# A change to a kernel

A Trainium2 kernel in Tile for eight cores. Each change is traced through the code before it is run; then its result is given, and at the end why.

## The inputs

From the reference program:

~~~python
kernel_name = 'mk_sandwich_d1_jaxref_r8_29403e'
_drawn_inputs = setup_float32
def setup_float32(seed: int=0):
    np.random.seed(seed)
    _w = jnp.asarray
    def _L0_attn_setup():
        import jax, jax.numpy as jnp
        import numpy as np
        import math
        B, L, D, H = (32, 64, 512, 32)
        HD = D // H
        key = jax.random.key(0)
        ks = jax.random.split(key, 9)
        s = 1.0 / math.sqrt(D)
        return {'x': jax.random.normal(ks[0], (B, L, D), jnp.float32), 'Wq': jax.random.normal(ks[1], (D, D), jnp.float32) * s, 'bq': jax.random.normal(ks[2], (D,), jnp.float32) * s, 'Wk': jax.random.normal(ks[3], (D, D), jnp.float32) * s, 'bk': jax.random.normal(ks[4], (D,), jnp.float32) * s, 'Wv': jax.random.normal(ks[5], (D, D), jnp.float32) * s, 'bv': jax.random.normal(ks[6], (D,), jnp.float32) * s, 'Wo': jax.random.normal(ks[7], (D, D), jnp.float32) * s, 'bo': jax.random.normal(ks[8], (D,), jnp.float32) * s}
    _L0_attn_in = _L0_attn_setup()
    def _L0_ffn_setup():
        import jax, jax.numpy as jnp
        import numpy as np
        THRESH_FACTOR = 0.7
        def _bitlinear(x, w, scale):
            w_abs = jnp.abs(w)
            thr = jnp.mean(w_abs) * THRESH_FACTOR
            wq = jnp.sign(w) * (w_abs > thr).astype(w.dtype)
            w_scaled = wq * scale
            return jnp.einsum('bsd,od->bso', x, w_scaled)
        key = jax.random.key(0)
        k1, k2, k3, k4 = jax.random.split(key, 4)
        dim, hidden = (512, 2048)
        x = jax.random.normal(k1, (2, 256, dim), dtype=jnp.float32)
        gate_w = jax.random.normal(k2, (hidden, dim), dtype=jnp.float32) / np.sqrt(dim)
        up_w = jax.random.normal(k3, (hidden, dim), dtype=jnp.float32) / np.sqrt(dim)
        down_w = jax.random.normal(k4, (dim, hidden), dtype=jnp.float32) / np.sqrt(hidden)
        return {'x': x, 'gate_w': gate_w, 'gate_scale': jnp.ones((hidden, 1), jnp.float32), 'up_w': up_w, 'up_scale': jnp.ones((hidden, 1), jnp.float32), 'down_w': down_w, 'down_scale': jnp.ones((dim, 1), jnp.float32)}
    _L0_ffn_in = _L0_ffn_setup()
    _d = {'L0_attn_x': _L0_attn_in['x'], 'L0_attn_Wq': _L0_attn_in['Wq'], 'L0_attn_bq': _L0_attn_in['bq'], 'L0_attn_Wk': _L0_attn_in['Wk'], 'L0_attn_bk': _L0_attn_in['bk'], 'L0_attn_Wv': _L0_attn_in['Wv'], 'L0_attn_bv': _L0_attn_in['bv'], 'L0_attn_Wo': _L0_attn_in['Wo'], 'L0_attn_bo': _L0_attn_in['bo'], 'L0_ffn_gate_w': _L0_ffn_in['gate_w'], 'L0_ffn_gate_scale': _L0_ffn_in['gate_scale'], 'L0_ffn_up_w': _L0_ffn_in['up_w'], 'L0_ffn_up_scale': _L0_ffn_in['up_scale'], 'L0_ffn_down_w': _L0_ffn_in['down_w'], 'L0_ffn_down_scale': _L0_ffn_in['down_scale']}
    _x0 = _d['L0_attn_x']
    _d['L0_attn_x'] = jax.random.normal(jax.random.fold_in(jax.random.key(0), 1), (2, 512, 512), dtype=_x0.dtype)
    del _x0
    return _d
def setup_float32(seed=0):
    import zlib
    import numpy as np
    out = dict(_drawn_inputs(seed))
    spreads = {'L0_ffn_gate_scale': (1.0, 0.2),
     'L0_ffn_up_scale': (1.0, 0.2),
     'L0_ffn_down_scale': (1.0, 0.2)}
    factors = {}
    for name, (base, spread) in spreads.items():
        noise = np.random.default_rng([zlib.crc32(name.encode()), seed]).standard_normal(out[name].shape)
        drawn = base * np.exp(spread * noise) if base else spread * noise
        out[name] = jnp.asarray(drawn.astype(out[name].dtype))
    for name, factor in factors.items():
        out[name] = (out[name] * factor).astype(out[name].dtype)
    return out
def setup_inputs():
    return {k: jnp.asarray(v).astype(jnp.bfloat16) for k, v in setup_float32(0).items()}
~~~

## The kernel

This version passes the check below.

~~~python
import concourse.bass as bass
from concourse import mybir
BF = mybir.dt.bfloat16
F32 = mybir.dt.float32
I32 = mybir.dt.int32
ET = mybir.EngineType
ALU = mybir.AluOpType
ACTF = mybir.ActivationFunctionType
AX = mybir.AxisListType
RG = [list(range(8))]
ALL = ("core_a", "core_b", "hbm")
HG = ("core_b", "hbm")
BIG = -1.0e30
SAFE = 75.0
def input_shard_spec():
    return {
        "L0_attn_x": (None, ALL, None),
        "L0_attn_Wq": (HG, None), "L0_attn_bq": (HG,),
        "L0_attn_Wk": (HG, None), "L0_attn_bk": (HG,),
        "L0_attn_Wv": (HG, None), "L0_attn_bv": (HG,),
        "L0_attn_Wo": (ALL, None),
        "L0_ffn_gate_w": (ALL, None),
        "L0_ffn_up_w": (ALL, None), "L0_ffn_up_scale": (ALL, None),
        "L0_ffn_down_w": (None, ALL),
    }
def kernel(tc, ins, outs):
    nc = tc.nc
    out = outs[0]
    V, A, T, G, S = nc.vector, nc.scalar, nc.tensor, nc.gpsimd, nc.sync
    with (
        tc.sbuf_pool(name="const", bufs=1) as cp,
        tc.sbuf_pool(name="sb", bufs=1) as sb,
        tc.sbuf_pool(name="work", bufs=2) as wk,
        tc.psum_pool(name="ps_s", bufs=2) as ps_s,
        tc.psum_pool(name="ps_o", bufs=1) as ps_o,
        tc.psum_pool(name="ps_m", bufs=2) as ps_m,
    ):
        man = tc.manual_schedule(engines={ET.Pool, ET.SP, ET.PE, ET.Activation, ET.DVE})
        man.__enter__()
        x = sb.tile([128, 512], BF, name="x")
        S.dma_start(out=x[:], in_=ins["L0_attn_x"].rearrange("b t d -> (b t) d"))
        A.preload_act_table_set("natural_log_exp_and_others")
        wqkv = sb.tile([128, 3, 512], BF, name="wqkv")
        for i, n in enumerate(("Wk", "Wq", "Wv")):
            S.dma_start(out=wqkv[:, i, :], in_=ins["L0_attn_" + n][:, :])
        gw = sb.tile([128, 2, 512], BF, name="gw")
        S.dma_start(out=gw[:], in_=ins["L0_ffn_gate_w"].rearrange("(t p) d -> p t d", p=128))
        uw = sb.tile([128, 2, 512], BF, name="uw")
        S.dma_start(out=uw[:], in_=ins["L0_ffn_up_w"].rearrange("(t p) d -> p t d", p=128))
        dw = sb.tile([128, 4, 256], BF, name="dw")
        S.dma_start(out=dw[:], in_=ins["L0_ffn_down_w"].rearrange("(t p) d -> p t d", p=128))
        vecs = cp.tile([128, 1], BF, name="vecs")
        with nc.allow_non_contiguous_dma("small vector"):
            S.dma_start(out=vecs[:, 0:1], in_=ins["L0_attn_bq"].rearrange("(p o) -> p o", o=1))
        bvr = cp.tile([1, 128], BF, name="bvr")
        S.dma_start(out=bvr[:], in_=ins["L0_attn_bv"].rearrange("(o d) -> o d", o=1))
        wo = sb.tile([64, 512], BF, name="wo")
        S.dma_start(out=wo[:], in_=ins["L0_attn_Wo"][:, :])
        gsr = cp.tile([16, 128], BF, name="gsr")
        S.dma_start(out=gsr[:], in_=ins["L0_ffn_gate_scale"].rearrange("(r p) o -> r (p o)", p=128))
        usb = cp.tile([128, 2], BF, name="usb")
        with nc.allow_non_contiguous_dma("small vector"):
            S.dma_start(out=usb[:], in_=ins["L0_ffn_up_scale"].rearrange("(t p) o -> p (t o)", p=128))
        scd = cp.tile([128, 512], BF, name="scd")
        S.dma_start(out=scd[:], in_=ins["L0_ffn_down_scale"].rearrange("h o -> (o h)").partition_broadcast(128))
        bor = cp.tile([1, 512], BF, name="bor")
        S.dma_start(out=bor[:], in_=ins["L0_attn_bo"].rearrange("(o d) -> o d", o=1))
        xh = []
        for h in range(2):
            t = sb.tile([64, 512], BF, name="xh%d" % h)
            for b in range(2):
                S.dma_start(out=t[32 * b:32 * b + 32, :], in_=ins["L0_attn_x"][b, 32 * h:32 * h + 32, :])
            xh.append(t)
        idn = cp.tile([128, 128], BF, name="idn")
        G.memset(idn[:], 1.0)
        G.affine_select(out=idn[:], in_=idn[:], compare_op=ALU.is_equal, fill=0.0, base=0,
                        pattern=[[-1, 128]], channel_multiplier=1)
        maskq = cp.tile([128, 128], BF, name="maskq")
        G.memset(maskq[:], 0.0)
        G.affine_select(out=maskq[:], in_=maskq[:], compare_op=ALU.is_ge, fill=BIG, base=0,
                        pattern=[[-1, 128]], channel_multiplier=1)
        maskk = cp.tile([128, 128], BF, name="maskk")
        G.memset(maskk[:], 0.0)
        G.affine_select(out=maskk[:], in_=maskk[:], compare_op=ALU.is_ge, fill=BIG, base=0,
                        pattern=[[1, 128]], channel_multiplier=-1)
        epst = cp.tile([128, 1], F32, name="epst")
        V.memset(epst[:], 1e-5)
        nhalf = cp.tile([128, 1], F32, name="nhalf")
        V.memset(nhalf[:], -0.5)
        onesf = cp.tile([128, 128], F32, name="onesf")
        V.memset(onesf[:], 1.0 / (2048 * 512))
        ones = cp.tile([128, 128], BF, name="ones")
        V.memset(ones[:], 1.0)
        sl = sb.tile([128, 2, 2, 256], BF, name="sl")
        V.memset(sl[:], 0.0)
        dpat = cp.tile([128, 2, 32], BF, name="dpat")
        V.memset(dpat[:], 0.0)
        for a in range(2):
            V.memset(dpat[:, a, 16 * a:16 * a + 16], 1.0)
        vz = sb.tile([128, 4, 4, 2, 32], BF, name="vz")
        V.memset(vz[:], 0.0)
        xg = sb.tile([128, 4, 8, 64], BF, name="xg")
        ms_all = sb.tile([128, 8, 3], F32, name="ms_all")
        og = [sb.tile([128, 8, 32], BF, name="og%d" % h) for h in range(2)]
        wgu = [[sb.tile([128, 8, 4, 128], BF, name="wgu%d%d" % (t, g)) for g in range(2)] for t in range(2)]
        wdn = [sb.tile([128, 8, 512], BF, name="wdn%d" % t) for t in range(2)]
        wot = sb.tile([128, 8, 4, 64], BF, name="wot")
        fin = [sb.tile([64, 8, 512], BF, name="fin%d" % h) for h in range(2)]
        cc_ctx = tc.collective(replica_groups=RG, sems=13,
                               shared_outs=[xg[:], ms_all[:], wot[:]] + [o[:] for o in og] + [f[:] for f in fin]
                               + [w[:] for r in wgu for w in r] + [w[:] for w in wdn])
        cc = cc_ctx.__enter__()
        sem = list(cc.sems)
        def gather(dst, src):
            n = dst
            nd = len(src.shape) - 1
            ax = " ".join("abc"[:nd])
            s = sem.pop()
            if nd > 1:
                dst = dst.rearrange("p r %s -> p r (%s)" % (ax, ax))
                src = src.rearrange("p %s -> p (%s)" % (ax, ax))
            cc.remote_dma_broadcast_einops(dst, src, remote_sem=s, repeat="R p f -> S p R f")
            cc.wait_inc(s, 16, acquire=[n])
        dm = cp.tile([128, 2, 8, 64], BF, name="dm")
        G.memset(dm[:], 1.0)
        for h in range(2):
            G.affine_select(out=dm[:, h].rearrange("p g (r t) -> p g r t", r=2),
                            in_=dm[:, h].rearrange("p g (r t) -> p g r t", r=2), compare_op=ALU.is_ge, fill=0.0,
                            base=32 * h, pattern=[[0, 8], [64, 2], [1, 32]], channel_multiplier=-1)
        def stats(src, nm):
            st = wk.tile([src.shape[0], 6], F32, name=nm + "st")
            V.bn_stats(out=st[:], in_=src)
            mv = wk.tile([src.shape[0], 2], F32, name=nm + "mv")
            V.bn_aggr(out=mv[:], in_=st[:])
            return mv
        mv = stats(x[:], "l1")
        pm = cp.tile([128, 2], F32, name="pm")
        V.reduce_sum(out=pm[:], in_=idn[:].rearrange("p (j a d) -> p a j d", j=4, a=2), axis=AX.XY)
        pmq = cp.tile([128, 2], F32, name="pmq")
        V.tensor_scalar(out=pmq[:], in0=pm[:], scalar1=0.25, scalar2=None, op0=ALU.mult)
        hself = cp.tile([128, 8], F32, name="hself")
        V.reduce_sum(out=hself[:], in_=idn[:].rearrange("p (h d) -> p h d", h=8), axis=AX.X)
        hsel = cp.tile([128, 8], BF, name="hsel")
        V.tensor_copy(out=hsel[:], in_=hself[:])
        lnv = wk.tile([128, 1], F32, name="lnv")
        A.activation(out=lnv[:], in_=mv[:, 1:2], func=ACTF.Ln, bias=epst[:])
        rs1 = wk.tile([128, 1], F32, name="rs1")
        A.activation(out=rs1[:], in_=lnv[:], func=ACTF.Exp, scale=-0.5)
        xn = sb.tile([128, 512], BF, name="xn")
        V.tensor_scalar(out=xn[:], in0=x[:], scalar1=mv[:, 0:1], scalar2=rs1[:], op0=ALU.subtract, op1=ALU.mult)
        wT = sb.tile([128, 3, 4, 128], BF, name="wT")
        def w_transpose(i, cpy):
            tq = ps_m.tile([128, 4, 128], BF, name="tq", tag="m")
            for k in range(4):
                T.transpose(tq[:, k, :], wqkv[:, i, 128 * k:128 * k + 128], idn[:])
            cpy(out=wT[:, i, :, :], in_=tq[:])
        def warm(n):
            wm = ps_m.tile([128, 512], F32, name="wm", tag="m")
            for _ in range(n):
                T.matmul(wm[:], lhsT=idn[:], rhs=wT[:, 0].rearrange("p k c -> p (k c)"), start=True, stop=True)
        w_transpose(0, A.copy)
        xnt = sb.tile([128, 8, 4, 64], BF, name="xnt")
        tps = [ps_s.tile([128, 3 if i == 0 else 1, 128], BF, name="tp%d" % i, tag="s") for i in range(2)]
        for k in range(4):
            T.transpose(tps[k // 3][:, k % 3, :], xn[:, 128 * k:128 * k + 128], idn[:])
        for b in range(2):
            for i, (cpy, k0, k1) in enumerate(((V.tensor_copy, 0, 3), (A.copy, 3, 4))):
                cpy(out=xnt[:, 4 * b:4 * b + 4, k0:k1, :],
                    in_=tps[i][:, :, 64 * b:64 * b + 64].unsqueeze(1).broadcast_to([128, 4, k1 - k0, 64]))
        s = sem.pop()
        cc.remote_dma_broadcast_einops(xg[:], xnt[:], remote_sem=s, rearrange="R p S k t -> S p k R t")
        cc.wait_inc(s, 16, acquire=[xg[:]])
        msum = sb.tile([128, 3], F32, name="msum")
        for i, w in enumerate((gw, uw)):
            junk = wk.tile([128, 1024], BF, name="junk")
            A.activation(out=junk[:], in_=w[:].rearrange("p a b -> p (a b)"), func=ACTF.Abs,
                         accum_out=msum[:, i:i + 1])
        V.tensor_reduce(out=msum[:, 2:3], in_=dw[:].rearrange("p a b -> p (a b)"), axis=AX.X, op=ALU.add,
                        apply_absolute_value=True)
        gather(ms_all[:], msum[:])
        w_transpose(1, A.copy)
        w_transpose(2, V.tensor_copy)
        raw = [sb.tile([128, 2, 4, 128], BF, name="raw%d" % t) for t in range(3)]
        def raw_gu(t, cpy):
            tr = ps_s.tile([128, 2, 4, 128], BF, name="tr", tag="s")
            for g, w in enumerate((gw, uw)):
                for k in range(4):
                    T.transpose(tr[:, g, k, :], w[:, t, 128 * k:128 * k + 128], idn[:])
            cpy(out=raw[t][:], in_=tr[:])
        raw_gu(0, V.tensor_copy)
        wot_s = sb.tile([128, 4, 64], BF, name="wot_s")
        tw = ps_m.tile([128, 4, 64], BF, name="tw", tag="m")
        for k in range(4):
            T.transpose(tw[:, k, :], wo[:, 128 * k:128 * k + 128], idn[0:64, 0:64])
        raw_gu(1, V.tensor_copy)
        A.copy(out=wot_s[:], in_=tw[:])
        gather(wot[:], wot_s[:])
        trd = ps_m.tile([128, 2, 4, 128], BF, name="trd", tag="m")
        for t in range(2):
            for d in range(4):
                T.transpose(trd[:, t, d, :], dw[:, d, 128 * t:128 * t + 128], idn[:])
        A.copy(out=raw[2][:], in_=trd[:])
        bqf = cp.tile([128, 1], F32, name="bqf")
        V.tensor_copy(out=bqf[:], in_=vecs[:])
        usf = cp.tile([128, 2], F32, name="usf")
        V.tensor_copy(out=usf[:], in_=usb[:])
        pms = ps_s.tile([128, 24], F32, name="pms", tag="s")
        T.matmul(pms[:], lhsT=onesf[:], rhs=ms_all[:].rearrange("p r c -> p (r c)"), start=True, stop=True)
        tg = ps_m.tile([128, 16], BF, name="tg", tag="m")
        T.transpose(tg[:], gsr[:], idn[0:16, 0:16])
        gsc = cp.tile([128, 16], F32, name="gsc")
        A.copy(out=gsc[:], in_=tg[:])
        mean = sb.tile([128, 3], F32, name="mean")
        V.reduce_sum(out=mean[:], in_=pms[:].rearrange("p (r c) -> p c r", r=8), axis=AX.X)
        thr = sb.tile([128, 2, 3], F32, name="thr")
        for s_ in range(2):
            V.tensor_scalar(out=thr[:, s_, :], in0=mean[:], scalar1=(0.7 if s_ == 0 else -0.7), scalar2=None,
                            op0=ALU.mult)
        def ternary_ops(t, i):
            dst = sb.tile([128, 512], BF, name="tern%d%d" % (t, i))
            src = (raw[t][:, i] if i < 2 else raw[2][:, t]).rearrange("p k c -> p (k c)")
            gt = sb.tile([128, 512], BF, name="gt%d%d" % (t, i))
            lt = sb.tile([128, 512], BF, name="lt%d%d" % (t, i))
            hi, lo = thr[:, 0, i:i + 1], thr[:, 1, i:i + 1]
            if i < 2:
                return dst, [
                    lambda: V.tensor_scalar(out=gt[:], in0=src, scalar1=hi, scalar2=None, op0=ALU.is_gt),
                    lambda: V.tensor_scalar(out=lt[:], in0=src, scalar1=lo, scalar2=None, op0=ALU.is_lt),
                    lambda: V.tensor_tensor(out=dst[:], in0=gt[:], in1=lt[:], op=ALU.subtract)]
            us = usf[:, t:t + 1]
            return dst, [
                lambda: V.tensor_scalar(out=gt[:], in0=src, scalar1=hi, scalar2=us, op0=ALU.is_gt, op1=ALU.mult),
                lambda: V.tensor_scalar(out=lt[:], in0=src, scalar1=lo, scalar2=us, op0=ALU.is_lt, op1=ALU.mult),
                lambda: V.tensor_tensor(out=gt[:], in0=gt[:], in1=lt[:], op=ALU.subtract),
                lambda: V.tensor_tensor(out=dst[:], in0=gt[:], in1=scd[:], op=ALU.mult)]
        w_c00, ops = ternary_ops(0, 0)
        for f in ops:
            f()
        qz = sb.tile([128, 2, 512], BF, name="qz")
        qT = sb.tile([128, 512], BF, name="qT")
        kT = sb.tile([128, 512], BF, name="kT")
        sq = sb.tile([128, 2, 512], BF, name="sq")
        pk = [ps_m.tile([128, 256], F32, name="pk%d" % i, tag="m") for i in range(2)]
        pq = [ps_o.tile([128, 256], F32, name="pq%d" % i, tag="po%d" % i) for i in range(2)]
        for i in range(2):
            for k in range(4):
                T.matmul(pk[i][:], lhsT=wT[:, 0, k, :], rhs=xg[:, k, 4 * i:4 * i + 4, :].rearrange("p r t -> p (r t)"),
                         start=(k == 0), stop=(k == 3))
        A.copy(out=kT[:, 0:256], in_=pk[0][:])
        V.tensor_copy(out=kT[:, 256:512], in_=pk[1][:])
        for i in range(2):
            for k in range(4):
                T.matmul(pq[i][:], lhsT=wT[:, 1, k, :],
                         rhs=xg[:, k, :, 32 * i:32 * i + 32], start=(k == 0), stop=(k == 3))
        A.activation(out=qT[:, 0:256], in_=pq[0][:], func=ACTF.Identity, bias=bqf[:])
        V.tensor_scalar(out=qT[:, 256:512], in0=pq[1][:], scalar1=bqf[:], scalar2=None, op0=ALU.add)
        A.activation(out=sq[:, 0, 0:256], in_=pq[0][:], func=ACTF.Square, bias=bqf[:])
        V.tensor_tensor(out=sq[:, 0, 256:512], in0=qT[:, 256:512], in1=qT[:, 256:512], op=ALU.mult)
        V.tensor_tensor(out=sq[:, 1, :], in0=kT[:], in1=kT[:], op=ALU.mult)
        for a in range(2):
            V.tensor_scalar(out=qz[:, a, :], in0=qT[:], scalar1=pmq[:, a:a + 1], scalar2=None, op0=ALU.mult)
        pv = ps_s.tile([128, 4, 128], F32, name="pv", tag="s")
        def v_proj(ts):
            for t in ts:
                for k in range(4):
                    T.matmul(pv[:, t, :], lhsT=xg[:, k, 2 * t:2 * t + 2, :].rearrange("p r t -> p (r t)"),
                             rhs=wT[:, 2, k, :], start=(k == 0), stop=False)
                T.matmul(pv[:, t, :], lhsT=ones[0:1, :], rhs=bvr[:], start=False, stop=True)
        v_proj((0, 1))
        pn = ps_m.tile([128, 2, 4, 8], F32, name="pn", tag="m")
        for i in (0, 1):
            for t in range(4):
                T.matmul(pn[:, i, t, :], lhsT=sq[:, i, 128 * t:128 * t + 128], rhs=hsel[:], start=True, stop=True)
        nmx = sb.tile([128, 2], BF, name="nmx")
        V.tensor_reduce(out=nmx[:], in_=pn[:].rearrange("p i t h -> p i (t h)"), axis=AX.X, op=ALU.max)
        pb = ps_m.tile([1, 2, 128], BF, name="pb", tag="m")
        for i in range(2):
            T.transpose(pb[:, i, :], nmx[:, i:i + 1], idn[:])
        v_proj((2, 3))
        for a in range(2):
            A.copy(out=vz[:, :, :, a, 16 * a:16 * a + 16],
                          in_=pv[:].rearrange("p t (j a d) -> p t j a d", j=4, a=2)[:, :, :, a, :])
        warm(4)
        bmx = sb.tile([1, 2], F32, name="bmx")
        V.tensor_reduce(out=bmx[:], in_=pb[:], axis=AX.X, op=ALU.max)
        flag = sb.tile([1, 1], I32, name="flag")
        V.tensor_scalar(out=flag[:], in0=bmx[:, 0:1], scalar1=bmx[:, 1:2], scalar2=0.98 * 16.0 * SAFE * SAFE,
                        op0=ALU.mult, op1=ALU.is_gt)
        fv = nc.values_load(flag[0:1, 0:1], engines=[ET.PE, ET.Activation, ET.DVE], min_val=0, max_val=1,
                            skip_runtime_bounds_check_because="flag is 0 or 1 by construction")
        slow_sem = tc.alloc_semaphore("slow")
        with tc.If(fv > 0):
            slow_attention(nc, tc, slow_sem, sb, ps_s, ps_o, ps_m, idn, qz, kT, vz, dpat, sl, maskq, maskk)
        def segs(u):
            if u < 2:
                return [(u, 0, 0), (u, 1, 256)]
            return [(a, kb, 256 * a + 128 * (kb - 2)) for a in range(2) for kb in (2, 3)]
        po = [None, None]
        units = [(h, jp, u) for h in range(2) for jp in range(2) for u in range(3)]
        sps, pts = {}, {}
        def s_unit(i):
            h, jp, u = units[i]
            ps = ps_s.tile([128, 2, 512], F32, name="ps", tag="s")
            for (a, kb, o) in segs(u):
                n = 256 - 64 * kb
                for jj in range(2):
                    g = slice(32 * (2 * jp + jj), 32 * (2 * jp + jj) + 32)
                    T.matmul(ps[:, jj, o:o + n], lhsT=kT[g, 128 * kb:128 * kb + 128],
                             rhs=qz[g, a, 256 * h + 64 * kb:256 * h + 256], start=True, stop=True,
                             tile_position=(g.start, 0))
            sps[i] = ps
        def e_unit(i):
            h, jp, u = units[i]
            ps = sps.pop(i)
            pt = wk.tile([128, 2, 512], BF, name="pt", bufs=4)
            if u < 2:
                A.activation(out=pt[:, :, 0:448], in_=ps[:, :, 0:448], func=ACTF.Exp)
                blk = pt[:].rearrange("p j (g c) -> p (j g) c", c=256)[:, :, 0:64]
            else:
                A.activation(out=pt[:].rearrange("p j (g c) -> p j g c", c=256)[:, :, :, 0:192],
                             in_=ps[:].rearrange("p j (g c) -> p j g c", c=256)[:, :, :, 0:192], func=ACTF.Exp)
                blk = pt[:].rearrange("p j (g c) -> p (j g) c", c=128)[:, :, 0:64]
            V.tensor_tensor(out=blk, in0=blk, in1=dm[:, h, 0:blk.shape[1], :], op=ALU.mult)
            pts[i] = pt
        def pv_unit(i):
            h, jp, u = units[i]
            pt = pts.pop(i)
            if jp == 0 and u == 0:
                po[h] = ps_o.tile([128, 2, 256], F32, name="po%d" % h)
                T.matmul(po[h][:].rearrange("p a q -> p (a q)"), lhsT=idn[:],
                         rhs=sl[:, h].rearrange("p a q -> p (a q)"), start=True, stop=False, skip_group_check=True)
            for (a, kb, o) in segs(u):
                n = 256 - 64 * kb
                for jj in range(2):
                    last = (u == 2 and a == 1 and kb == 3)
                    c0 = 64 * jp + 32 * jj
                    c1 = 64 * (1 - jp) + 32 * jj
                    T.matmul(po[h][c0:c0 + 32, 0, 64 * kb:256], lhsT=vz[:, kb, 2 * jp + jj, a, :],
                             rhs=pt[:, jj, o:o + n], start=False, stop=last, tile_position=(0, c0),
                             skip_group_check=True)
                    T.matmul(po[h][c1:c1 + 32, 1, 64 * kb:256], lhsT=dpat[:, a, :],
                             rhs=pt[:, jj, o:o + n], start=False, stop=last, tile_position=(0, c1),
                             skip_group_check=True)
        def normalise(h):
            lnd = wk.tile([128, 256], F32, name="lnd")
            A.activation(out=lnd[:], in_=po[h][:, 1, :], func=ACTF.Ln)
            rec = wk.tile([128, 256], F32, name="rec")
            A.activation(out=rec[:], in_=lnd[:], func=ACTF.Exp, scale=-1.0)
            ot = sb.tile([128, 256], BF, name="ot%d" % h)
            for i in range(2):
                r0, r1 = 64 * i, 64 * (1 - i)
                V.tensor_tensor(out=ot[r0:r0 + 64, :], in0=po[h][r0:r0 + 64, 0, :], in1=rec[r1:r1 + 64, :],
                                op=ALU.mult)
            s = sem.pop()
            cc.remote_dma_broadcast_einops(og[h][:], ot[:].rearrange("p (s t) -> p s t", s=8), remote_sem=s,
                                           rearrange="R p S f -> S p R f")
            cc.wait_inc(s, 16, acquire=[og[h][:]])
        def rstd(mv, nm):
            ve = wk.tile([64, 1], F32, name=nm + "ve")
            V.tensor_scalar(out=ve[:], in0=mv[:, 1:2], scalar1=1e-5, scalar2=None, op0=ALU.add)
            rs = wk.tile([64, 1], F32, name=nm + "rs")
            G.tensor_tensor(out=rs[:], in0=ve[:], in1=nhalf[0:64, :], op=ALU.pow)
            return rs
        def proj_mm(h):
            pp = ps_m.tile([64, 512], F32, name="pp", tag="m")
            for b in range(2):
                T.matmul(pp[32 * b:32 * b + 32, :], lhsT=ones[0:1, 0:32], rhs=bor[:], start=True, stop=False,
                         tile_position=(0, 32 * b), skip_group_check=True)
            for k in range(4):
                for b in range(2):
                    T.matmul(pp[32 * b:32 * b + 32, :], lhsT=og[h][:, 4 * b + k, :], rhs=wot[:, :, k, :],
                             start=False, stop=(k == 3), tile_position=(0, 32 * b), skip_group_check=True)
            return pp
        def ln2(h, pp):
            mv = stats(pp[:], "l2")
            return mv, rstd(mv, "l2")
        def ln2_apply(h, pp, mv, rs):
            x1 = sb.tile([64, 512], F32, name="x1%d" % h)
            V.tensor_scalar(out=x1[:], in0=pp[:], scalar1=mv[:, 0:1], scalar2=rs[:], op0=ALU.subtract, op1=ALU.mult)
            V.tensor_tensor(out=x1[:], in0=x1[:], in1=xh[h][:], op=ALU.add)
            return x1
        def ln3(h, x1):
            mv = stats(x1[:], "l3")
            return mv, rstd(mv, "l3")
        def ln3_apply(h, x1, mv, rs):
            xn2 = sb.tile([64, 512], BF, name="xn2%d" % h)
            V.tensor_scalar(out=xn2[:], in0=x1[:], scalar1=mv[:, 0:1], scalar2=rs[:], op0=ALU.subtract, op1=ALU.mult)
            xT = sb.tile([128, 4, 64], BF, name="xT%d" % h)
            t2 = ps_m.tile([128, 4, 64], BF, name="t2", tag="m")
            for k in range(4):
                T.transpose(t2[:, k, :], xn2[:, 128 * k:128 * k + 128], idn[0:64, 0:64])
            V.tensor_copy(out=xT[:], in_=t2[:])
            return xT
        hid = [sb.tile([128, 16, 64], BF, name="hid%d" % h) for h in range(2)]
        def up_mm(h, xT, u):
            t, q = u // 2, u % 2
            pg = ps_s.tile([128, 2, 512], F32, name="pg", tag="s")
            for g in range(2):
                for i in range(4):
                    for k in range(4):
                        T.matmul(pg[:, g, 64 * i:64 * i + 64], lhsT=wgu[t][g][:, 4 * q + i, k, :],
                                 rhs=xT[:, k, :], start=(k == 0), stop=(k == 3))
            return pg
        def up_act(h, pg, u):
            sg = wk.tile([128, 256], F32, name="sg")
            for i in range(4):
                m = 2 * (4 * (u % 2) + i) + u // 2
                A.activation(out=sg[:, 64 * i:64 * i + 64], in_=pg[:, 0, 64 * i:64 * i + 64], func=ACTF.Silu,
                             scale=gsc[:, m:m + 1])
            V.tensor_tensor(out=hid[h][:, 4 * u:4 * u + 4, :].rearrange("p a b -> p (a b)"),
                            in0=pg[:, 1, 0:256], in1=sg[:], op=ALU.mult)
        def down_mm(h):
            pd = ps_m.tile([128, 512], F32, name="pd", tag="m")
            for u in range(8):
                for t in range(2):
                    T.matmul(pd[64 * t:64 * t + 64, :], lhsT=hid[h][:, 8 * t + u, :], rhs=wdn[t][:, u, :],
                             start=(u == 0), stop=(u == 7), tile_position=(0, 64 * t), skip_group_check=True)
            return pd
        def finish(h, pd, x1):
            ya = wk.tile([64, 512], F32, name="ya")
            A.copy(out=ya[:], in_=pd[64:128, :])
            V.tensor_tensor(out=ya[:], in0=pd[0:64, :], in1=ya[:], op=ALU.add)
            mv = stats(ya[:], "l4")
            rs = rstd(mv, "l4")
            y = wk.tile([64, 512], F32, name="y")
            V.tensor_scalar(out=y[:], in0=ya[:], scalar1=mv[:, 0:1], scalar2=rs[:], op0=ALU.subtract, op1=ALU.mult)
            yo = sb.tile([64, 512], BF, name="yo%d" % h)
            V.tensor_tensor(out=yo[:], in0=y[:], in1=x1[:], op=ALU.add)
            gather(fin[h][:], yo[:])
        s_unit(0)
        s_unit(1)
        gather(wgu[0][0][:].rearrange("p r k c -> p r (k c)"), w_c00[:])
        todo = []
        dst = {}
        for (t, i) in ((0, 1), (1, 0), (1, 1), (0, 2), (1, 2)):
            w, ops = ternary_ops(t, i)
            out_ = (wgu[t][i][:].rearrange("p r k c -> p r (k c)") if i < 2 else wdn[t][:])
            dst[(t, i)] = (out_, w[:])
            todo += ops
        for f in todo[0:3]:
            f()
        todo = todo[3:]
        gather(*dst[(0, 1)])
        for i in range(12):
            e_unit(i)
            if i + 2 < 12:
                s_unit(i + 2)
            if i >= 1:
                pv_unit(i - 1)
            for f in todo[0:2]:
                f()
            todo = todo[2:]
            if i == 1:
                gather(*dst[(1, 0)])
            if i == 7:
                normalise(0)
                gather(*dst[(1, 1)])
            if i < 9:
                warm(1)
            if i == 10:
                pp0 = proj_mm(0)
        pv_unit(11)
        mr = ln2(0, pp0)
        normalise(1)
        gather(*dst[(0, 2)])
        gather(*dst[(1, 2)])
        A.preload_act_table(ACTF.Silu)
        x10 = ln2_apply(0, pp0, *mr)
        mr = ln3(0, x10)
        xT0 = ln3_apply(0, x10, *mr)
        pg = {}
        pg[0] = up_mm(0, xT0, 0)
        pp1 = proj_mm(1)
        mr = ln2(1, pp1)
        pg[1] = up_mm(0, xT0, 1)
        up_act(0, pg[0], 0)
        up_act(0, pg[1], 1)
        pg[2] = up_mm(0, xT0, 2)
        x11 = ln2_apply(1, pp1, *mr)
        mr = ln3(1, x11)
        up_act(0, pg[2], 2)
        pg[3] = up_mm(0, xT0, 3)
        up_act(0, pg[3], 3)
        xT1 = ln3_apply(1, x11, *mr)
        for u in range(2):
            up_act(1, up_mm(1, xT1, u), u)
        pd0 = down_mm(0)
        for u in range(2, 4):
            up_act(1, up_mm(1, xT1, u), u)
        finish(0, pd0, x10)
        finish(1, down_mm(1), x11)
        cc_ctx.__exit__(None, None, None)
        for h in range(2):
            for b in range(2):
                S.dma_start(out=out[b].rearrange("(r h t) f -> h t r f", h=2, t=32)[h],
                            in_=fin[h][32 * b:32 * b + 32, :, :])
        man.__exit__(None, None, None)
def slow_attention(nc, tc, sem, sb, ps_s, ps_o, ps_m, idn, qz, kT, vz, dpat, sl, maskq, maskk):
    V, A, T = nc.vector, nc.scalar, nc.tensor
    qn = sb.tile([128, 2, 512], BF, name="qn")
    kn = sb.tile([128, 2, 512], BF, name="kn")
    vd = sb.tile([128, 4, 4, 2, 64], BF, name="vd")
    e = sb.tile([128, 2], F32, name="e")
    ne = sb.tile([128, 2], F32, name="ne")
    mpad = sb.tile([128, 128], BF, name="mpad")
    spt = sb.tile([128, 2, 2, 512], BF, name="spt")
    rec = sb.tile([128, 512], F32, name="srec")
    ss = [ps_s.tile([128, 2, 512], F32, name="ss%d" % i, tag="s") for i in range(2)]
    tm = ps_m.tile([128, 128], BF, name="tm", tag="m")
    pb = [ps_o.tile([128, 512], F32, name="pslow%d" % jp, tag="po%d" % jp) for jp in range(2)]
    count = [0]
    def step(eng, *fs):
        if count[0]:
            eng.wait_ge(sem, count[0])
        for f in fs:
            last = f()
        last.then_inc(sem, 1)
        count[0] += 1
    done = {}
    with tc.tile_critical(name="slow", done=done):
        for h in range(2):
            step(V, lambda: V.tensor_copy(
                out=qn[:].rearrange("p a (r h t) -> p a r h t", r=8, h=2)[:, :, :, h, :],
                in_=qz[:, :, 256 * h:256 * h + 256].rearrange("p a (r t) -> p a r t", r=8)))
        for a in range(2):
            step(V, lambda: V.reduce_sum(out=e[:, a:a + 1], axis=AX.X,
                                         in_=idn[:].rearrange("p (j c) -> p c j", j=4)[:, 16 - 16 * a, :]))
        step(V, lambda: V.tensor_scalar(out=ne[:], in0=e[:], scalar1=-1.0, scalar2=1.0, op0=ALU.mult, op1=ALU.add))
        for a in range(2):
            step(V, lambda: V.tensor_scalar(out=kn[:, a, :], in0=kT[:], scalar1=ne[:, a:a + 1], scalar2=e[:, a:a + 1],
                                            op0=ALU.mult, op1=ALU.add))
            step(V, lambda: V.tensor_copy(out=vd[:, :, :, a, 0:32], in_=vz[:, :, :, a, :]))
            for kb in range(4):
                step(V, lambda: V.tensor_copy(out=vd[:, kb, :, a, 32:64],
                                              in_=dpat[:, a:a + 1, :].broadcast_to([128, 4, 32])))
        step(V, lambda: V.memset(mpad[:], 0.0))
        for qt in range(4):
            w = 128 * (qt + 1)
            for jp in range(2):
                step(T, *[lambda a=a, jj=jj: T.matmul(
                    ss[jj][:, a, 0:w], lhsT=qn[64 * jp + 32 * jj:64 * jp + 32 * jj + 32, a, 128 * qt:128 * qt + 128],
                    rhs=kT[64 * jp + 32 * jj:64 * jp + 32 * jj + 32, 0:w], start=True, stop=True,
                    tile_position=(64 * jp + 32 * jj, 0)) for a in range(2) for jj in range(2)])
                for jj in range(2):
                    for a in range(2):
                        step(V, lambda: V.tensor_tensor(out=ss[jj][:, a, w - 128:w], in0=ss[jj][:, a, w - 128:w],
                                                        in1=maskq[:], op=ALU.add))
                        c = 32 * (2 * jp + jj) + 16 * (1 - a)
                        step(V, lambda: V.tensor_reduce(out=mpad[:, c:c + 1], in_=ss[jj][:, a, 0:w], axis=AX.X,
                                                        op=ALU.max, negate=True))
            step(T, lambda: T.transpose(tm[:], mpad[:], idn[:]))
            for a in range(2):
                step(V, lambda: V.scalar_tensor_tensor(
                    out=qn[:, a, 128 * qt:128 * qt + 128], in0=tm[:], scalar=e[:, a:a + 1],
                    in1=qn[:, a, 128 * qt:128 * qt + 128], op0=ALU.mult, op1=ALU.add))
        for jp in range(2):
            for kb in range(4):
                n = 512 - 128 * kb
                q = slice(128 * kb, 512)
                step(T, *[lambda a=a, jj=jj: T.matmul(
                    ss[a][:, jj, 0:n], lhsT=kn[64 * jp + 32 * jj:64 * jp + 32 * jj + 32, a, 128 * kb:128 * kb + 128],
                    rhs=qn[64 * jp + 32 * jj:64 * jp + 32 * jj + 32, a, q], start=True, stop=True,
                    tile_position=(64 * jp + 32 * jj, 0)) for a in range(2) for jj in range(2)])
                for a in range(2):
                    for jj in range(2):
                        step(V, lambda: V.tensor_tensor(out=ss[a][:, jj, 0:128], in0=ss[a][:, jj, 0:128],
                                                        in1=maskk[:], op=ALU.add))
                    step(A, lambda: A.activation(out=spt[:, a, :, 0:n], in_=ss[a][:, :, 0:n], func=ACTF.Exp))
                step(T, *[lambda a=a, jj=jj: T.matmul(
                    pb[jp][64 * jj:64 * jj + 64, q], lhsT=vd[:, kb, 2 * jp + jj, a, :], rhs=spt[:, a, jj, 0:n],
                    start=(kb == 0 and a == 0), stop=(kb == 3 and a == 1), tile_position=(0, 64 * jj),
                    skip_group_check=True) for a in range(2) for jj in range(2)])
            for jj in range(2):
                step(V, lambda: V.reciprocal(out=rec[64 * jj + 32:64 * jj + 64, :],
                                             in_=pb[jp][64 * jj + 32:64 * jj + 64, :]))
                for h in range(2):
                    step(V, lambda: V.tensor_tensor(
                        out=sl[64 * jp + 32 * jj:64 * jp + 32 * jj + 32, h, 0, :].rearrange("p (r t) -> p r t", r=8),
                        in0=pb[jp][64 * jj:64 * jj + 32, :].rearrange("p (r h t) -> p r h t", r=8, h=2)[:, :, h, :],
                        in1=rec[64 * jj + 32:64 * jj + 64, :].rearrange("p (r h t) -> p r h t", r=8, h=2)[:, :, h, :],
                        op=ALU.mult))
        step(V, lambda: V.memset(sl[:, :, 1, :], 1.0))
        step(V, lambda: V.memset(qz[:], 0.0))
        step(V, lambda: V.memset(vz[:], 0.0))
        step(V, lambda: V.memset(dpat[:], 0.0))
        done[(sem, count[0])] = [t[:] for t in [qn, kn, vd, e, ne, mpad, spt, rec, tm, qz, vz, dpat, sl, kT, idn,
                                                maskq, maskk] + ss + pb]
~~~

## The check

Each version is built for the chip and then run in the instruction-level simulator with its race detector on. The run must end, and the outputs must be finite and agree with the reference within bounds. A version can fail by a data race, a semaphore race, a deadlock, NaN or inf, wrong values, a read of memory that it has not written, or a refusal by the build. The simulator fills memory that was never written with NaN and refuses most reads of bytes that still belong to an earlier tile. Tile gives a tile its slot at its first write; tiles of one tag take their slots in the order in which the code first writes them, while other ready work may be reordered; a deadlock over slots is found when the kernel is built.

## Change 1, to the kernel above

~~~diff
--- before.py
+++ after.py
@@ -154,10 +154,11 @@
             for k in range(4):
                 T.transpose(tq[:, k, :], wqkv[:, i, 128 * k:128 * k + 128], idn[:])
             cpy(out=wT[:, i, :, :], in_=tq[:])
-        def warm(n):
+        def warm(n, w=512):
             wm = ps_m.tile([128, 512], F32, name="wm", tag="m")
             for _ in range(n):
-                T.matmul(wm[:], lhsT=idn[:], rhs=wT[:, 0].rearrange("p k c -> p (k c)"), start=True, stop=True)
+                T.matmul(wm[:, 0:w], lhsT=idn[:], rhs=wT[:, 0].rearrange("p k c -> p (k c)")[:, 0:w],
+                         start=True, stop=True)
         w_transpose(0, A.copy)
         xnt = sb.tile([128, 8, 4, 64], BF, name="xnt")
         tps = [ps_s.tile([128, 3 if i == 0 else 1, 128], BF, name="tp%d" % i, tag="s") for i in range(2)]
@@ -195,11 +196,6 @@
         raw_gu(1, V.tensor_copy)
         A.copy(out=wot_s[:], in_=tw[:])
         gather(wot[:], wot_s[:])
-        trd = ps_m.tile([128, 2, 4, 128], BF, name="trd", tag="m")
-        for t in range(2):
-            for d in range(4):
-                T.transpose(trd[:, t, d, :], dw[:, d, 128 * t:128 * t + 128], idn[:])
-        A.copy(out=raw[2][:], in_=trd[:])
         bqf = cp.tile([128, 1], F32, name="bqf")
         V.tensor_copy(out=bqf[:], in_=vecs[:])
         usf = cp.tile([128, 2], F32, name="usf")
@@ -236,18 +232,20 @@
         w_c00, ops = ternary_ops(0, 0)
         for f in ops:
             f()
+        warm(2)
         qz = sb.tile([128, 2, 512], BF, name="qz")
         qT = sb.tile([128, 512], BF, name="qT")
         kT = sb.tile([128, 512], BF, name="kT")
         sq = sb.tile([128, 2, 512], BF, name="sq")
-        pk = [ps_m.tile([128, 256], F32, name="pk%d" % i, tag="m") for i in range(2)]
-        pq = [ps_o.tile([128, 256], F32, name="pq%d" % i, tag="po%d" % i) for i in range(2)]
+        pk = [ps_o.tile([128, 256], F32, name="pk%d" % i, tag="po%d" % i) for i in range(2)]
+        pq = [ps_m.tile([128, 256], F32, name="pq%d" % i, tag="m") for i in range(2)]
         for i in range(2):
             for k in range(4):
                 T.matmul(pk[i][:], lhsT=wT[:, 0, k, :], rhs=xg[:, k, 4 * i:4 * i + 4, :].rearrange("p r t -> p (r t)"),
                          start=(k == 0), stop=(k == 3))
         A.copy(out=kT[:, 0:256], in_=pk[0][:])
         V.tensor_copy(out=kT[:, 256:512], in_=pk[1][:])
+        V.tensor_tensor(out=sq[:, 1, :], in0=kT[:], in1=kT[:], op=ALU.mult)
         for i in range(2):
             for k in range(4):
                 T.matmul(pq[i][:], lhsT=wT[:, 1, k, :],
@@ -256,7 +254,6 @@
         V.tensor_scalar(out=qT[:, 256:512], in0=pq[1][:], scalar1=bqf[:], scalar2=None, op0=ALU.add)
         A.activation(out=sq[:, 0, 0:256], in_=pq[0][:], func=ACTF.Square, bias=bqf[:])
         V.tensor_tensor(out=sq[:, 0, 256:512], in0=qT[:, 256:512], in1=qT[:, 256:512], op=ALU.mult)
-        V.tensor_tensor(out=sq[:, 1, :], in0=kT[:], in1=kT[:], op=ALU.mult)
         for a in range(2):
             V.tensor_scalar(out=qz[:, a, :], in0=qT[:], scalar1=pmq[:, a:a + 1], scalar2=None, op0=ALU.mult)
         pv = ps_s.tile([128, 4, 128], F32, name="pv", tag="s")
@@ -266,31 +263,26 @@
                     T.matmul(pv[:, t, :], lhsT=xg[:, k, 2 * t:2 * t + 2, :].rearrange("p r t -> p (r t)"),
                              rhs=wT[:, 2, k, :], start=(k == 0), stop=False)
                 T.matmul(pv[:, t, :], lhsT=ones[0:1, :], rhs=bvr[:], start=False, stop=True)
-        v_proj((0, 1))
-        pn = ps_m.tile([128, 2, 4, 8], F32, name="pn", tag="m")
-        for i in (0, 1):
-            for t in range(4):
-                T.matmul(pn[:, i, t, :], lhsT=sq[:, i, 128 * t:128 * t + 128], rhs=hsel[:], start=True, stop=True)
+        pn = ps_o.tile([128, 2, 4, 8], F32, name="pn", tag="po0")
+        for t in range(4):
+            T.matmul(pn[:, 1, t, :], lhsT=sq[:, 1, 128 * t:128 * t + 128], rhs=hsel[:], start=True, stop=True)
+        v_proj((0, 1, 2))
+        for t in range(4):
+            T.matmul(pn[:, 0, t, :], lhsT=sq[:, 0, 128 * t:128 * t + 128], rhs=hsel[:], start=True, stop=True)
         nmx = sb.tile([128, 2], BF, name="nmx")
         V.tensor_reduce(out=nmx[:], in_=pn[:].rearrange("p i t h -> p i (t h)"), axis=AX.X, op=ALU.max)
-        pb = ps_m.tile([1, 2, 128], BF, name="pb", tag="m")
+        v_proj((3,))
+        for a in range(2):
+            A.copy(out=vz[:, :, :, a, 16 * a:16 * a + 16],
+                   in_=pv[:].rearrange("p t (j a d) -> p t j a d", j=4, a=2)[:, :, :, a, :])
+        pb = ps_o.tile([1, 2, 128], BF, name="pb", tag="po1")
         for i in range(2):
             T.transpose(pb[:, i, :], nmx[:, i:i + 1], idn[:])
-        v_proj((2, 3))
-        for a in range(2):
-            A.copy(out=vz[:, :, :, a, 16 * a:16 * a + 16],
-                          in_=pv[:].rearrange("p t (j a d) -> p t j a d", j=4, a=2)[:, :, :, a, :])
-        warm(4)
         bmx = sb.tile([1, 2], F32, name="bmx")
         V.tensor_reduce(out=bmx[:], in_=pb[:], axis=AX.X, op=ALU.max)
         flag = sb.tile([1, 1], I32, name="flag")
         V.tensor_scalar(out=flag[:], in0=bmx[:, 0:1], scalar1=bmx[:, 1:2], scalar2=0.98 * 16.0 * SAFE * SAFE,
                         op0=ALU.mult, op1=ALU.is_gt)
-        fv = nc.values_load(flag[0:1, 0:1], engines=[ET.PE, ET.Activation, ET.DVE], min_val=0, max_val=1,
-                            skip_runtime_bounds_check_because="flag is 0 or 1 by construction")
-        slow_sem = tc.alloc_semaphore("slow")
-        with tc.If(fv > 0):
-            slow_attention(nc, tc, slow_sem, sb, ps_s, ps_o, ps_m, idn, qz, kT, vz, dpat, sl, maskq, maskk)
         def segs(u):
             if u < 2:
                 return [(u, 0, 0), (u, 1, 256)]
@@ -309,6 +301,18 @@
                              rhs=qz[g, a, 256 * h + 64 * kb:256 * h + 256], start=True, stop=True,
                              tile_position=(g.start, 0))
             sps[i] = ps
+        s_unit(0)
+        s_unit(1)
+        trd = ps_m.tile([128, 2, 4, 128], BF, name="trd", tag="m")
+        for t in range(2):
+            for d in range(4):
+                T.transpose(trd[:, t, d, :], dw[:, d, 128 * t:128 * t + 128], idn[:])
+        warm(3)
+        fv = nc.values_load(flag[0:1, 0:1], engines=[ET.PE, ET.Activation, ET.DVE], min_val=0, max_val=1,
+                            skip_runtime_bounds_check_because="flag is 0 or 1 by construction")
+        slow_sem = tc.alloc_semaphore("slow")
+        with tc.If(fv > 0):
+            slow_attention(nc, tc, slow_sem, sb, ps_o, ps_m, (sps[0], sps[1]), idn, qz, kT, vz, dpat, sl, maskq, maskk)
         def e_unit(i):
             h, jp, u = units[i]
             ps = sps.pop(i)
@@ -361,12 +365,13 @@
             rs = wk.tile([64, 1], F32, name=nm + "rs")
             G.tensor_tensor(out=rs[:], in0=ve[:], in1=nhalf[0:64, :], op=ALU.pow)
             return rs
-        def proj_mm(h):
-            pp = ps_m.tile([64, 512], F32, name="pp", tag="m")
-            for b in range(2):
-                T.matmul(pp[32 * b:32 * b + 32, :], lhsT=ones[0:1, 0:32], rhs=bor[:], start=True, stop=False,
-                         tile_position=(0, 32 * b), skip_group_check=True)
-            for k in range(4):
+        def proj_mm(h, pp=None, ks=(0, 1, 2, 3)):
+            if pp is None:
+                pp = ps_m.tile([64, 512], F32, name="pp", tag="m")
+                for b in range(2):
+                    T.matmul(pp[32 * b:32 * b + 32, :], lhsT=ones[0:1, 0:32], rhs=bor[:], start=True, stop=False,
+                             tile_position=(0, 32 * b), skip_group_check=True)
+            for k in ks:
                 for b in range(2):
                     T.matmul(pp[32 * b:32 * b + 32, :], lhsT=og[h][:, 4 * b + k, :], rhs=wot[:, :, k, :],
                              start=False, stop=(k == 3), tile_position=(0, 32 * b), skip_group_check=True)
@@ -427,8 +432,7 @@
             yo = sb.tile([64, 512], BF, name="yo%d" % h)
             V.tensor_tensor(out=yo[:], in0=y[:], in1=x1[:], op=ALU.add)
             gather(fin[h][:], yo[:])
-        s_unit(0)
-        s_unit(1)
+        A.copy(out=raw[2][:], in_=trd[:])
         gather(wgu[0][0][:].rearrange("p r k c -> p r (k c)"), w_c00[:])
         todo = []
         dst = {}
@@ -443,6 +447,8 @@
         gather(*dst[(0, 1)])
         for i in range(12):
             e_unit(i)
+            if i == 0:
+                warm(3)
             if i + 2 < 12:
                 s_unit(i + 2)
             if i >= 1:
@@ -450,23 +456,24 @@
             for f in todo[0:2]:
                 f()
             todo = todo[2:]
-            if i == 1:
-                gather(*dst[(1, 0)])
+            if i in (1, 2):
+                gather(*dst[(1, i - 1)])
             if i == 7:
                 normalise(0)
-                gather(*dst[(1, 1)])
+                gather(*dst[(0, 2)])
+                gather(*dst[(1, 2)])
             if i < 9:
-                warm(1)
+                warm(1, 256)
             if i == 10:
-                pp0 = proj_mm(0)
+                pp0 = proj_mm(0, None, (0, 1))
         pv_unit(11)
+        proj_mm(0, pp0, (2, 3))
         mr = ln2(0, pp0)
         normalise(1)
-        gather(*dst[(0, 2)])
-        gather(*dst[(1, 2)])
         A.preload_act_table(ACTF.Silu)
         x10 = ln2_apply(0, pp0, *mr)
         mr = ln3(0, x10)
+        warm(12)
         xT0 = ln3_apply(0, x10, *mr)
         pg = {}
         pg[0] = up_mm(0, xT0, 0)
@@ -495,7 +502,7 @@
                 S.dma_start(out=out[b].rearrange("(r h t) f -> h t r f", h=2, t=32)[h],
                             in_=fin[h][32 * b:32 * b + 32, :, :])
         man.__exit__(None, None, None)
-def slow_attention(nc, tc, sem, sb, ps_s, ps_o, ps_m, idn, qz, kT, vz, dpat, sl, maskq, maskk):
+def slow_attention(nc, tc, sem, sb, ps_o, ps_m, ss, idn, qz, kT, vz, dpat, sl, maskq, maskk):
     V, A, T = nc.vector, nc.scalar, nc.tensor
     qn = sb.tile([128, 2, 512], BF, name="qn")
     kn = sb.tile([128, 2, 512], BF, name="kn")
@@ -505,7 +512,6 @@
     mpad = sb.tile([128, 128], BF, name="mpad")
     spt = sb.tile([128, 2, 2, 512], BF, name="spt")
     rec = sb.tile([128, 512], F32, name="srec")
-    ss = [ps_s.tile([128, 2, 512], F32, name="ss%d" % i, tag="s") for i in range(2)]
     tm = ps_m.tile([128, 128], BF, name="tm", tag="m")
     pb = [ps_o.tile([128, 512], F32, name="pslow%d" % jp, tag="po%d" % jp) for jp in range(2)]
     count = [0]
@@ -579,9 +585,11 @@
                         in0=pb[jp][64 * jj:64 * jj + 32, :].rearrange("p (r h t) -> p r h t", r=8, h=2)[:, :, h, :],
                         in1=rec[64 * jj + 32:64 * jj + 64, :].rearrange("p (r h t) -> p r h t", r=8, h=2)[:, :, h, :],
                         op=ALU.mult))
+        for t in ss:
+            step(V, lambda: V.memset(t[:], 0.0))
         step(V, lambda: V.memset(sl[:, :, 1, :], 1.0))
         step(V, lambda: V.memset(qz[:], 0.0))
         step(V, lambda: V.memset(vz[:], 0.0))
         step(V, lambda: V.memset(dpat[:], 0.0))
         done[(sem, count[0])] = [t[:] for t in [qn, kn, vd, e, ne, mpad, spt, rec, tm, qz, vz, dpat, sl, kT, idn,
-                                                maskq, maskk] + ss + pb]
+                                                maskq, maskk, *ss, *pb]]
~~~

### Trace

1. Inventory, in diff order.
- `warm` gains `w`: columns 0:w of tag `m`.
- The `trd` transposes move from before `bqf` to after `s_unit(1)`. The copy to `raw[2]` moves after the If.
- `warm(2)` is added before `qz`.
- `pk` moves to `po0`/`po1`, `pq` to tag `m`.
- `sq[:, 1]` is computed earlier.
- `pn` goes to `po0`, `pb` to `po1`. `v_proj` is split (0,1,2)/(3), `warm(4)` is dropped.
- `s_unit(0)`, `s_unit(1)`, `trd` and `warm(3)` come before `values_load` and the If.
- `slow_attention` takes `sps[0]`, `sps[1]` as `ss` and clears them at its end.
- `proj_mm` is split by `ks`.
- Gathers move: (1,1) to i=2, (0,2) and (1,2) to i=7. More warms are added, including `warm(12)`.

2. PSUM space. `ps_s`: 2 slots of [128,2,512] F32 = 4096 B, 4 banks. `ps_o`: tags `po0`, `po1`, one bank each. `ps_m`: 2 banks; `trd` is 2·4·128·2 = 2048 B, one bank. The total is 8 of 8. `pk` is 1024 B, `pn` 256 B, `pb` 512 B. No slot grows.

3. Tag `m` by first write: `tq`, `tq`, `tq`, `tw`, `tg`, `wm`, `pq0`, `pq1`, `trd`, `wm`, [`tm` in the If], `wm`... `pq0` needs `tg` or `wm` free: `tg` is read by `A.copy(out=gsc...)`, traced earlier, and `wm` has no reader. `trd` takes a slot once `pq0` has been read by Identity and Square on ScalarE, or `pq1` by the VectorE add. None of those readers waits on `trd`.

4. Does `tm` find a slot while `trd` is live? `trd` is read only after the If by `A.copy(out=raw[2][:], in_=trd[:])`. The `wm` of `warm(3)` has only TensorE writers before the If, so its slot is releasable. Strict rotation would give `tm` the slot of `trd` and form a cycle, but slots come from a free pool, where the `wm` slot is the free one. Two slots hold `trd` and `tm`. This remains a tight spot, though no cycle follows.

5. Tag `po0`: `pk0`, `pn`, `pslow0`, `po0`. `pk0` is last read by `A.copy(out=kT[:, 0:256]...)`, which waits only on `pk0`. `pn` is last read by the `nmx` reduce. Tag `po1`: `pk1` (read by VectorE into `kT`), `pb` (read by the `bmx` reduce), `pslow1`, `po1`. All these readers precede the If. The chain closes.

6. `pn` is now written in two parts. `pn[:, 1, t, :]` uses `sq[:, 1]`, whose multiply now follows both halves of `kT`. `pn[:, 0, t, :]` uses `sq[:, 0]`. Does the later `start=True` damage the first part? As the Trainium skill's PSUM page states, the flag clears written-bits over the bank and quadrants, not data, and each `pn` matmul is a complete group. All 64 columns hold data when `nmx` reads them. In `pv`, groups t=0..2 close before t=3 starts, and `pn` lies in another bank.

7. `pb` transposes BF to BF, unit step, even 128-element runs at byte 0 and 256; each pair fills an aligned word. `bmx` reads both halves. Partition 0 only, as its shape says.

8. Tag `s`: `tp0`, `tp1`, `tr`, `tr`, `pms`, `pv`, `ps0`, `ps1`, `ps2`... `ps0` takes the slot of `pms` (read by `mean`), `ps1` that of `pv` (read by the two `vz` copies, traced before). The removed `ss` tiles are the same two slots. `ps2` waits for `e_unit(0)`, traced before `s_unit(2)`.

9. Are all columns read by `e_unit` written? Unit 0: `segs(0)` = (0,0,0),(0,1,256): columns 0:256 and 256:448; exp reads 0:448. Unit 1 is the same with a=1. Unit 2: 0:128, 128:192, 256:384, 384:448; the read is 0:192 of each 256. Covered. The row tiles 0 and 32 go to `jj` = 0 and 1, distinct banks.

10. Slow branch taken: scores of units 0 and 1 were made from the true `qz`. Would `pt` still be harmless? `V.memset(t[:], 0.0)` on both `ss` gives exp = 1, and `vz`, `dpat` are zero, so `po` keeps `sl` alone. The later units use `qz` = 0. Each `step` waits on the count and increments, so the two new memsets follow the `ss` readers. The lambda runs inside `step` at once, so `t` is right. They write F32 over two banks; the PSUM layout runs on into the next bank on VectorE. `done` still lists `*ss`, which orders `e_unit`'s reads after them.

11. The first slow matmul rewrites `ss` after `s_unit` in different row tiles (`ss[0][:, 1]` had row 32, now row 0). It comes behind the first VectorE steps through `eng.wait_ge`. Those steps rewrite `qn`, from `qz`; `qz` itself is cleared only at the end, a write-after-read that the critical block orders. Closed for `ss` as well, since the block is one unit after its inputs.

12. `raw[2]` readers: the ternary ops of (0,2) and (1,2), called only from `todo`. 17 ops in all; 3 run first, leaving 14. i=0: (1,0) ops 1-2. i=1: (1,0) op 3, (1,1) op 1. i=2: (1,1) ops 2-3. i=3,4: the four of (0,2). i=5,6: the four of (1,2).
- Gather at i=1 is `dst[(1, 0)]`, complete.
- At i=2 it is `dst[(1, 1)]`, complete in that very trip, before the gather line.
- At i=7 both down weights are complete.

13. Semaphores: xg, ms_all, wot, four wgu, two wdn, two og, two fin = 13 pops of `sems=13`. Each has its own increment and `wait_inc`, so moving gathers does not mix counts. Every core issues the same order.

14. `proj_mm(0, None, (0, 1))` at i=10 starts both quadrants with the bias, then adds k=0,1. Between it and `(2, 3)` run trip 11's `pv_unit(10)` and `pv_unit(11)`, which write `po1`; i=10 and 11 have no warm (`i < 9`). No start touches the `pp0` bank, so the bits survive. k=3 stops, and `ln2` follows.

15. `warm(12)`: `wm` takes the slot beside `pp0`; `t2` then needs `pp0` or `wm` free. `ln2_apply(0...)`, the last `pp0` reader, is traced earlier. `pp1` and `t2` alternate afterwards. `warm(1, 256)` writes 256 columns, never read. Its operand slice is [128,256] on both sides.

16. Weighing. No value or ordering fault appeared. The riskiest access is `tm` beside the live `trd` over the If; the freed `wm` slot of `warm(3)` closes it. Next is the reuse of `sps[0]`, `sps[1]` in the slow branch, closed by the two memsets and `*ss` in `done`. The forecast is a pass.

Verdict before the run: it passes the check (chance of passing: 84 in 100).

### Result

The version passed the check.

## Why change 1 passed

A near version read memory that it had not written, or went out of bounds:

~~~text
concourse.bass_interp.WorkerFailure: Worker process crashed during simulation: 1 (exit code 1), 2 (exit code 1), 3 (exit code 1), 4 (exit code 1), 5 (exit code 1), 6 (exit code 1), 7 (exit code 1), 8 (exit code 1)
Worker 1 raised RuntimeError: Attempt to read data for sbuf tensor tern10_874 (id: 90) accessed memory that's uninitialized
(The other workers' errors are in this exception's `raised`, and on stderr.)
~~~

From that version to this one:

~~~diff
--- before.py
+++ after.py
@@ -446,6 +446,4 @@
         todo = todo[3:]
         gather(*dst[(0, 1)])
-        gather(*dst[(1, 0)])
-        gather(*dst[(1, 1)])
         for i in range(12):
             e_unit(i)
@@ -459,4 +457,6 @@
                 f()
             todo = todo[2:]
+            if i in (1, 2):
+                gather(*dst[(1, i - 1)])
             if i == 7:
                 normalise(0)
~~~

The easiest place to break is the send of a ternary weight before its last VectorE operation has been issued. Each `gather(*dst[...])` pushes `w[:]`, and the bytes exist only after the closing `out=dst[:]` operation from `todo`.

In the near version `gather(*dst[(1, 0)])` and `gather(*dst[(1, 1)])` stood ahead of `for i in range(12)`. Only `for f in todo[0:3]` had run, which are the three operations of (0, 1). The source tile of (1, 0) had no writer yet. The message names it: `tern10_874 ... uninitialized`, where `tern%d%d` with t=1, i=0 gives `tern10`. A dependency is drawn from earlier writes, so a later writer cannot protect the read. The rule that never-written memory is filled with NaN and that a read of it can fail a version comes from the check, and the message confirms that this read was refused.

This version sends them by `if i in (1, 2): gather(*dst[(1, i - 1)])`, after `for f in todo[0:2]`. Of 17 operations, 14 remain when the loop starts. Trips 0 and 1 run four: all three of (1, 0) and one of (1, 1). Trip 2 runs the last two of (1, 1). The down weights take eight more in trips 3 to 6, before the gathers at i=7.

On a chip. No chip run of this version is shown, and a pass in the simulator leaves that open.

The trace in hindsight. Step 12 decided the outcome: its 17, 3 and 14 recount correctly, and so do its trips. It closed the very risk that the near version's run shows, though step 16 ranked `tm` beside `trd` as riskiest instead. Step 4 leaned on slots coming from a free pool; the build settles that no cycle arises. Step 11 is thin: "the block is one unit after its inputs" does not itself order TensorE row tiles. Whether the slow branch of steps 10 and 11 was entered is not shown, so its values count as not run.

To carry over. When a send is moved across a loop that runs deferred operations from a list, count the operations consumed per trip and confirm that the sent tile's last writer is issued before the send.
